# A change to a kernel

A Trainium2 kernel in Tile. Each change is traced through the code before it is run; then its result is given, and at the end why.

## The reference

~~~python
import numpy as np
import jax
import jax.numpy as jnp
def _softmax(x, axis=-1):
    return jax.nn.softmax(x, axis=axis)
def _gelu(x):
    return jax.nn.gelu(x, approximate=True)
def _silu(x):
    return jax.nn.silu(x)
def _sigmoid(x):
    return jax.nn.sigmoid(x)
def _layernorm(x, axis=-1, eps=1e-5):
    m = jnp.mean(x, axis=axis, keepdims=True)
    v = jnp.var(x, axis=axis, keepdims=True)
    return (x - m) / jnp.sqrt(v + eps)
def _scatter_add(tgt, idx, src, axis=0):
    return tgt.at[idx].add(src)
def _segment_sum(src, seg, n):
    return jax.ops.segment_sum(src, seg, n)
kernel_name = 'mk_rec_standalone_d1_rec_5d73a8'
def setup_inputs(seed: int = 0):
    np.random.seed(seed)
    _w = jnp.asarray
    def _rec_inputs():
        import jax
        import jax.numpy as jnp
        _rk = jax.random.key(seed)
        r_feat = -0.000292821 + 1.00034 * jax.random.normal(jax.random.fold_in(_rk, 1), (16384, 256), jnp.float32)
        r_bids = jax.random.randint(jax.random.fold_in(_rk, 2), (16384,), 0, 8, jnp.int32)
        return r_feat, r_bids
    r_feat, r_bids = _rec_inputs()
    def _L0_rec_setup():
        import jax, jax.numpy as jnp
        import numpy as np
        B = 8
        LMAX = 3072
        IN_DIM = 256
        RED = 8
        EPS = 1e-05
        NEG = -1000000000.0
        key = jax.random.key(seed)
        ks = jax.random.split(key, 8)
        N = 16384
        d = IN_DIM
        dqk = d // RED
        feat = jax.random.normal(ks[0], (N, d), jnp.float32)
        bids = jnp.sort(jax.random.randint(ks[1], (N,), 0, B)).astype(jnp.int32)
        s = 1.0 / np.sqrt(d)
        Wq = jax.random.normal(ks[2], (d, dqk), jnp.float32) * s
        Wk = jax.random.normal(ks[3], (d, dqk), jnp.float32) * s
        Wv = jax.random.normal(ks[4], (d, d), jnp.float32) * s
        Wt = jax.random.normal(ks[5], (d, d), jnp.float32) * s
        gamma = jnp.ones((d,), jnp.float32)
        beta = jnp.zeros((d,), jnp.float32)
        return {'feat': feat, 'bids': bids, 'Wq': Wq, 'Wk': Wk, 'Wv': Wv, 'Wt': Wt, 'gamma': gamma, 'beta': beta}
    _L0_rec_all = _L0_rec_setup()
    _L0_rec_in = {k: v for k, v in _L0_rec_all.items() if k in ('Wq', 'Wk', 'Wv', 'Wt', 'gamma', 'beta', )}
    del _L0_rec_all
    return {
        "r_feat": r_feat,
        "r_bids": r_bids,
        "L0_rec_Wq": _L0_rec_in["Wq"],
        "L0_rec_Wk": _L0_rec_in["Wk"],
        "L0_rec_Wv": _L0_rec_in["Wv"],
        "L0_rec_Wt": _L0_rec_in["Wt"],
        "L0_rec_gamma": _L0_rec_in["gamma"],
        "L0_rec_beta": _L0_rec_in["beta"],
    }
def reference(r_feat, r_bids, L0_rec_Wq, L0_rec_Wk, L0_rec_Wv, L0_rec_Wt, L0_rec_gamma, L0_rec_beta):
    import jax
    import jax.numpy as jnp
    def _L0_rec_ref(feat, bids, Wq, Wk, Wv, Wt, gamma, beta):
        import jax, jax.numpy as jnp
        import numpy as np
        B = 8
        LMAX = 3072
        IN_DIM = 256
        RED = 8
        EPS = 1e-05
        NEG = -1000000000.0
        N, d = feat.shape
        q = feat @ Wq
        k = feat @ Wk
        v = feat @ Wv
        starts = jnp.searchsorted(bids, jnp.arange(B, dtype=bids.dtype))
        pos = jnp.arange(N, dtype=bids.dtype) - starts[bids]
        def pad(x):
            return jnp.zeros((B, LMAX, x.shape[-1]), x.dtype).at[bids, pos].set(x)
        qp, kp, vp = (pad(q), pad(k), pad(v))
        mask = jnp.zeros((B, LMAX), bool).at[bids, pos].set(True)
        scores = jnp.einsum('bld,bmd->blm', qp, kp)
        scores = jnp.where(mask[:, None, :], scores, NEG)
        attn = jax.nn.softmax(scores, axis=-1)
        rp = jnp.einsum('blm,bmd->bld', attn, vp)
        r = rp[bids, pos]
        t = r @ Wt
        mu = t.mean(axis=0)
        var = t.var(axis=0)
        tn = (t - mu) / jnp.sqrt(var + EPS) * gamma + beta
        return feat + jax.nn.relu(tn)
    y = _L0_rec_ref(r_feat, r_bids, L0_rec_Wq, L0_rec_Wk, L0_rec_Wv, L0_rec_Wt, L0_rec_gamma, L0_rec_beta)
    return y
~~~

## The kernel

This version passes the check below. Parts that the changes do not touch are left out, as marked.

~~~python
from contextlib import ExitStack
import concourse.bass as bass
import concourse.tile as tile
from concourse import mybir
from concourse.bass import ds, ts
from concourse.masks import make_identity
from concourse._compat import with_exitstack
F32 = mybir.dt.float32
I32 = mybir.dt.int32
BF16 = mybir.dt.bfloat16
F16 = mybir.dt.float16
F8 = mybir.dt.float8e4
# ... lines 13 to 17 left out
P = 128
NB = 8
# ... lines 20 to 22 left out
CH = 512
CT = CH // P
CAP = (LMAX // CH + 1) * CH
FT = 6
FW = FT * P
# ... lines 28 to 43 left out
):
    nc = tc.nc
    N, D = feat.shape
    DQ = wq.shape[1]
    J = N // P
    DH = D // P
    assert J == P and N == P * J and DH == 2 and DQ == 32
    const = ctx.enter_context(tc.tile_pool(name="const", bufs=1))
# ... lines 52 to 56 left out
    ident = const.tile([P, P], F32, name="ident")
# ... lines 58 to 64 left out
    eps_t = const.tile([P, 1], F32, name="eps_t")
    nc.vector.memset(eps_t, EPS)
    ridx = const.tile([P, J], I32, name="ridx")
    with ExitStack() as att:
        keep = att.enter_context(tc.tile_pool(name="keep", bufs=1))
# ... lines 70 to 74 left out
        wvt = keep.tile([P, DH, D], F32, name="wvt")
        with ExitStack() as prep:
            pp = prep.enter_context(tc.tile_pool(name="prep", bufs=1))
# ... lines 78 to 104 left out
            irow = pp.tile([P, P], F32, name="irow")
# ... lines 106 to 113 left out
            shift = pp.tile([P, P], F32, name="shift")
# ... lines 115 to 156 left out
            sel = pp.tile([NB, P], F32, name="sel")
# ... lines 158 to 190 left out
            def tmp(name):
                return pp.tile([P, J], F32, name=name)
# ... lines 193 to 227 left out
            gbase = pp.tile([P, NB], F32, name="gbase")
# ... lines 229 to 253 left out
            edge = pp.tile([P, 2, NB], F32, name="edge")
            for side, (a, c) in enumerate(((0, -LMAX), (LMAX - 1, -1))):
                at, at2 = tmp(f"at{side}"), tmp(f"at2{side}")
# ... lines 257 to 268 left out
            zrow = pp.tile([P, NB], F32, name="zrow")
# ... lines 270 to 284 left out
        seg = att.enter_context(tc.tile_pool(name="seg", bufs=1))
        work = att.enter_context(tc.tile_pool(name="work", bufs=2))
# ... lines 287 to 291 left out
        acc = seg.tile([P, CT, D], F32, name="acc")
        den = seg.tile([P, CT], F32, name="den")
        nmax = seg.tile([P, CT], F32, name="nmax")
        for b in range(NB):
# ... lines 296 to 315 left out
            with tc.tile_pool(name=f"psA{b}", bufs=2, space=PSUM) as psA:
                with tc.For_i(0, n_chunks) as c:
# ... lines 318 to 326 left out
                    xT = work.tile([P, DH, CH], F32, tag="xT", name=f"xT{b}")
# ... lines 328 to 401 left out
    GT = 8
    fin = ctx.enter_context(tc.tile_pool(name="fin", bufs=1))
    io = ctx.enter_context(tc.tile_pool(name="io", bufs=3))
    psF = ctx.enter_context(tc.tile_pool(name="psF", bufs=1, space=PSUM))
    tt = [fin.tile([P, GT, D], F32, name=f"tt{g}") for g in range(J // GT)]
    stat = {k: fin.tile([P, D], F32, name=k) for k in ("mean", "scale")}
# ... lines 408 to 419 left out
    ps_m = psF.tile([P, 2, D], F32, name="ps_m")
# ... lines 421 to 434 left out
    for g in range(J // GT):
        nc.vector.tensor_tensor(tt[g], tt[g], over_tokens(stat["mean"]), ALU.subtract)
        sq = io.tile([P, GT, D], F32, tag="y", name=f"sq{g}")
# ... lines 438 to 442 left out
    nc.vector.tensor_mul(stat["scale"], stat["scale"], gamma_bc)
# ... lines 444 to 449 left out
        nc.vector.tensor_tensor(y, tt[g], over_tokens(stat["scale"]), ALU.mult)
# ... lines 451 to 453 left out
ENGINES = ("PE", "ACT", "DVE", "POOL", "SP")
RINGS = {"POOL": 48, "SP": 40, "ACT": 16}
class Op:
    __slots__ = (
        "n", "eng", "emit", "dma", "when", "seq", "waits", "needed", "bit", "val",
        "know", "slot", "loose", "carrier", "quiet",
    )
class Program:
    def __init__(self, nc):
# ... lines 463 to 473 left out
        self.loose, self.done = nc.alloc_semaphore("of_rows"), nc.alloc_semaphore("groups_done")
# ... lines 475 to 504 left out
        o.eng, o.emit, o.dma, o.when = eng, emit, dma, self.when
# ... lines 506 to 605 left out
    def values_of_waits(self):
# ... lines 607 to 627 left out
        done, at = set(), {e: 0 for e in ENGINES}
        moved = True
        while moved:
            moved = False
            for e, ops in order.items():
                while at[e] < len(ops) and all(d.carrier in done for d in ops[at[e]].waits):
# ... lines 634 to 636 left out
        for e, ops in order.items():
            assert at[e] == len(ops), (e, at[e], len(ops), [(d.eng, d.n) for d in ops[at[e]].waits])
        return order
    def run(self):
# ... lines 641 to 662 left out
        def stream(eng):
            ops = order[eng]
            def go(e):
                k = 0
                while k < len(ops):
# ... lines 668 to 672 left out
                    end = k
# ... lines 674 to 689 left out
        self.pg, self.when = pg, when
    def __enter__(self):
        self.old, self.pg.when = self.pg.when, self.when
    def __exit__(self, *_):
        self.pg.when = self.old
class Fast(Program):
    def given(self, e, k):
        return _Given(self, (e, k))
    def mm(self, out, lhsT, rhs, start=True, stop=True):
        return self.op(
            "PE", lambda e: e.matmul(out, lhsT, rhs, start=start, stop=stop, skip_group_check=True),
            [lhsT, rhs], [out],
        )
    def tr(self, out, in_, ident):
        return self.op("PE", lambda e: e.transpose(out, in_, ident), [in_, ident], [out])
    def act(self, out, in_, func, bias=0.0, scale=1.0):
        more = [x for x in (bias, scale) if not isinstance(x, (int, float))]
        return self.op(
            "ACT", lambda e: e.activation(out, in_, func, bias=bias, scale=scale), [in_, *more], [out]
        )
    def copy(self, eng, out, in_):
        if eng == "ACT":
            return self.op("ACT", lambda e: e.copy(out, in_), [in_], [out])
        return self.op(eng, lambda e: e.tensor_copy(out, in_), [in_], [out])
    def tt(self, out, a, b, op, eng="DVE"):
        return self.op(eng, lambda e: e.tensor_tensor(out, a, b, op), [a, b], [out])
    def ts(self, out, a, s1, op0, s2=None, op1=ALU.bypass, accum=None, eng="DVE"):
        more = [x for x in (s1, s2) if x is not None and not isinstance(x, (int, float))]
        outs = [out] if accum is None else [out, accum]
        return self.op(
            eng,
            lambda e: e.tensor_scalar(
                out, a, s1, s2, op0, op1, accum_out=accum, **({"saturate": False} if out.dtype == F8 else {})
            )
            if accum is not None
            else e.tensor_scalar(out, a, s1, s2, op0, op1),
            [a, *more], outs,
        )
    def stt(self, out, a, s, b, op0, op1, accum=None):
        more = [s] if not isinstance(s, (int, float)) else []
        outs = [out] if accum is None else [out, accum]
        return self.op(
            "DVE",
            lambda e: e.scalar_tensor_tensor(out, a, s, b, op0, op1, accum_out=accum)
            if accum is not None
            else e.scalar_tensor_tensor(out, a, s, b, op0, op1),
            [a, b, *more], outs,
        )
    def red(self, out, in_, op=ALU.add):
        return self.op("DVE", lambda e: e.tensor_reduce(out, in_, AX.X, op), [in_], [out])
    def scan(self, out, a, b):
        return self.op(
            "DVE", lambda e: e.tensor_tensor_scan(out, a, b, 0.0, ALU.mult, ALU.add), [a, b], [out]
        )
    def recip(self, out, in_):
        return self.op("DVE", lambda e: e.reciprocal(out, in_), [in_], [out])
    def tr32(self, out, in_):
        return self.op("DVE", lambda e: e.transpose(out, in_), [in_], [out])
    def set(self, eng, out, value):
        return self.op(eng, lambda e: e.memset(out, value), [], [out])
# ... lines 750 to 757 left out
    def dma(self, queue, out, in_, after=()):
        return self.op(queue, lambda e: e.dma_start(out, in_), [in_], [out], dma=True, after=after)
# ... lines 760 to 777 left out
def fast_path(nc, feat, bids, wq, wk, wv, wt, gamma, beta, out, bad):
    N, D = feat.shape
    DQ = wq.shape[1]
    J = N // P
    DH = D // P
    assert J == P and N == P * J and DH == 2 and DQ == 32
    GT = 8
    NG = J // GT
    NL = NB + 1
    TT = NB * FT
    TS = TT - 2
    EDGE = (NB - 2) * FW + 4 * P
    QA, QB = 4 * P, 2 * P
    pg = Fast(nc)
# ... lines 792 to 794 left out
    end = start
    plan = []
    def at(name, shape, dtype, off):
        h = nc.alloc_sbuf_tensor_at(name, shape, dtype, offset=off)
        pg.place(h, "SB", off, mybir.dt.size(dtype))
        return h
    def new(name, shape, dtype=F32):
        nonlocal end
        size = mybir.dt.size(dtype)
        for d in shape[1:]:
            size *= d
        plan.append((name, shape, dtype, end))
        h = at(name, shape, dtype, end)
        end += size + -size % 32
        return h
    def many(name, n, w=1):
        return cut(new(name, [P, n * w]), *[w] * n)
    def cut(h, *widths):
        ends = [sum(widths[: i + 1]) for i in range(len(widths))]
        return [h[:, x - w : x] for x, w in zip(ends, widths)]
    def addr(h):
        return pg.where[h.name][1]
    def slot_of(e, u):
        return e * FT + u - (2 if e else 0)
    def tiles_of(e):
        return FT if e else 4
    rooms = [new(f"room{i}", [P, GT, D]) for i in range(5)]
    xs = new("xs", [P, TS, D])
    hot = new("hot", [P, NG // 2, GT, P], F8)
    SQ = 4
    tk = new("tk", [P, TS + SQ, D])
    sq = [tk[:, TS + i, :] for i in range(SQ)]
    vs, k = [None] * 2, [None] * 2
    at_end = addr(tk) + TS * D * 4
    pb = new("pb", [P, FT, QB])
    vs[1] = new("vs1", [P, FT, D + 1])
    at_scores = end
# ... lines 832 to 841 stand in the diff
    it16 = new("it16", [P, FT * P], F16)
    irow, jc, turn_of = new("irow", [P, P]), new("jc", [P, FT]), new("turn_of", [1, NG])
# ... lines 844 to 875 stand in the diff
    cnt7, ew = new("cnt7", [P, 2, 2]), new("ew", [P, 2, FT])
    hc, s7 = new("hc", [P, NG // 2]), new("s7", [P, 2, 2])
    mask, idx = new("mask", [P, TT]), new("idx", [P, TT + LT], I32)
    reads_r, rdens = new("reads_r", [P, TT]), new("rdens", [P, TT])
    rid_f, one_b = new("rid_f", [P, 2, LT]), new("one_b", [P, 1], BF16)
# ... lines 881 to 889 stand in the diff
    we = new("we", [P, P])
    tmp_at = addr(tk) + (3 * FT - 4) * D * 4
    tmp_end = addr(tk) + TS * D * 4
    def tmp(name, shape, dtype=F32):
        nonlocal tmp_at
        size = mybir.dt.size(dtype)
        for d in shape[1:]:
            size *= d
        h = at(name, shape, dtype, tmp_at)
        tmp_at += size + -size % 32
        assert tmp_at <= tmp_end
        return h
    wv_sb, wt_sb, wvT = tmp("wv_sb", [P, DH, D]), tmp("wt_sb", [P, DH, D]), tmp("wvT", [P, DH, D])
    zt = tmp("zt", [P, D])
    b_i, bs_i = (tmp(x, [P, J], I32) for x in ("b_i", "bs_i"))
    tri, onesb, sm, sa, sc_ = (
        tmp("tri", [P, P], BF16), tmp("onesb", [P, P], BF16), tmp("sm", [P, P]), tmp("sa", [P, P]),
        tmp("sc", [P, P]),
    )
    dif, shf = tmp("dif", [P, P], BF16), tmp("shf", [P, P], BF16)
    bs_f, own0, own1, neg = (tmp(x, [P, J]) for x in ("bs_f", "own0", "own1", "neg"))
    nwi, wfl = tmp("nwi", [P, 2], I32), tmp("wfl", [P, 2])
# ... lines 912 to 918 stand in the diff
    b_f, tok, same, own = (tmp(x, [P, J]) for x in ("b_f", "tok", "same", "own"))
    lose, row = (tmp(x, [P, J]) for x in ("lose", "row"))
    pci = tmp("pci", [P, 1], I32)
    st_bc, st_lo, st_hi = (tmp(x, [P, NB]) for x in ("st_bc", "st_lo", "st_hi"))
    at1, at2 = tmp("at1", [P, J]), tmp("at2", [P, J])
    at_h = tmp("at_h", [P, J], BF16)
    pos, below, above = tmp("pos", [P, J]), tmp("below", [P, J]), tmp("above", [P, J])
    row_i = tmp("row_i", [P, J], I32)
    g16, gcmp = tmp("g16", [1, NG]), tmp("gcmp", [1, NB, NG])
    gcmp2 = at("gcmp2", [1, NB, NG], F32, addr(row))
    from_, past = tmp("from_", [1, 10]), tmp("past", [1, 10])
    tcmp, tcmp2 = tmp("tcmp", [1, 10, NG]), tmp("tcmp2", [1, 10, NG])
    grp, parts_i = tmp("grp", [1, NB]), tmp("parts_i", [P, 1], I32)
    assert end >= at_lists + 8192
    room.enter_context(nc.sbuf_tensor("arena", [P, (end - start + 31) // 4], F32))
# ... lines 934 to 938 left out
    ps_s, ps_o, ps_m = bank[0:4], bank[4:6], bank[6:8]
    turn = [0]
    def nb():
        turn[0] += 1
        return ps_m[turn[0] % 2]
    ORDER = (0, 1, 2, 3, 4, 5, 6, 15, 14, 13, 12, 7, 8, 9, 10, 11)
    t_rows = nc.dram_tensor("t_rows", [NB * FW, D], F32, kind="Internal").ap()
    row_of = nc.dram_tensor("row_of", [N, 1], I32, kind="Internal").ap()
    edge_of = nc.dram_tensor("edge_of", [N], BF16, kind="Internal").ap()
    def over_j(x, n=NB):
        return x.unsqueeze(2).to_broadcast([P, n, J])
    def over_e(x, n=NB):
        return x.unsqueeze(1).to_broadcast([P, n, J])
# ... lines 952 to 955 left out
    pg.dma("SP", b_i[:], bids2)
    pg.dma("SP", w4[:, :, 0:DQ], wq.rearrange("(h p) m -> p h m", p=P))
    pg.dma("SP", w4[:, :, 3 * DQ : 4 * DQ], wk.rearrange("(h p) m -> p h m", p=P))
    pg.dma("ACT", wv_sb[:], wv.rearrange("(h p) m -> p h m", p=P))
    pg.dma("ACT", wt_sb[:], wt.rearrange("(h p) m -> p h m", p=P))
    pg.iota(irow[:], [[1, P]], 0)
    pg.iota(pcol[:], [[0, 1]], 1)
    pg.set("POOL", zt[:], 0.0)
    pg.iota(pci[:], [[0, 1]], 1)
    pg.iota(ecol[:], [[1, NB]], 0)
    pg.iota(it16[:], [[1, FT * P]], 0)
    pg.iota(rcol[:], [[P, FT]], 1)
    pg.iota(tok[:], [[1, J]], J)
    pg.set("DVE", ones[:], 1.0)
    pg.set("DVE", onesb[:], 1.0)
    pg.set("DVE", one_b[:], 1.0)
    pg.set("DVE", bs_i[96:P, :], -1)
    pg.ts(tri[:], irow[:], pcol[:], ALU.is_gt)
    pg.ts(pm[:], pcol[:], float(PS), ALU.is_lt)
    pg.ts(shf[:], irow[:], pcol[:], ALU.subtract, 1.0, ALU.is_equal)
    pg.stt(dif[:], irow[:], pcol[:], shf[:], ALU.is_equal, ALU.subtract)
    pg.ts(dl[:, :, J : J + 1], pcol[:].unsqueeze(1).to_broadcast([P, 2, 1]), 0.0, ALU.is_gt, float(J), ALU.mult)
    pg.ts(nwi[:, 0:1], pci[:], -1, ALU.mult)
    pg.tt(nwi[:, 0:1], nwi[:, 0:1], pci[:], ALU.bitwise_and)
    pg.copy("DVE", wfl[:, 0:1], nwi[:, 0:1])
    pg.tt(wfl[:, 1:2], pcol[:], wfl[:, 0:1], ALU.subtract)
# ... lines 982 to 984 left out
    def blank(h):
        for b in bank[h]:
            pg.copy(
                "ACT", b[:].rearrange("p (n c) -> p n c", n=4), ones[:].unsqueeze(1).to_broadcast([P, 4, P])
            )
    def zero_rows(e):
        n = tiles_of(e)
        pg.copy(
            "ACT", xs[:, slot_of(e, 0) : slot_of(e, 0) + n, :], zt[:].unsqueeze(1).to_broadcast([P, n, D])
        )
    zero_rows(0)
    blank(slice(4, 6))
    pg.dma("SP", bs_i[0 : P - PS, :], bids2[PS:P, :])
    pg.set("POOL", reads_r[:], 0.0)
# ... lines 999 to 1012 stand in the diff
        n = hi - lo
        ps = ps or nb()
        last = lm[:, lo:hi, J - 1 : J].rearrange("p e x -> p (e x)")
        pg.mm(ps[:, 0:n], tri[:], last)
        pg.mm(ps[:, n : 2 * n], onesb[:], last)
        def first():
            pg.copy("DVE", cbeg[:, lo:hi], ps[:, 0:n])
        def then():
            pg.copy("DVE", n_bc[:, lo:hi], ps[:, n : 2 * n])
            pg.ts(n_1[:, lo:hi], ps[:, n : 2 * n], 1.0, ALU.max)
        def last_():
            up = min(hi, NB)
            pg.ts(armf[:, lo:up], n_bc[0:1, lo:up], 4.0 * P, ALU.is_ge)
            pg.stt(tiles_i[:, lo:up], n_bc[0:1, lo:up], 5.0 * P, armf[:, lo:up], ALU.is_ge, ALU.add)
        return first, then, last_
    def spread(e, ps=None, eng="ACT"):
        b = (ps or nb())[:, QB : QB + J]
        pg.mm(b, dif[:], lm[:, e, :], start=True, stop=False)
        pg.mm(b, shf[:], lm[:, e, J - 1 : J].to_broadcast([P, J]), start=False, stop=True)
        pg.copy(eng, dl[:, e % 2, 0:J], b)
    def list_tests(e, T, part=None):
# ... lines 1034 to 1037 left out
        if e < NB:
            at_ = e * FT
            pg.ts(mask[:, at_ : at_ + T], rcol[:, 0:T], n_1[:, e : e + 1], ALU.is_ge, NEG, ALU.mult)
            pg.ts(reads_r[:, at_ : at_ + T], rcol[:, 0:T], n_bc[:, e : e + 1], ALU.is_lt)
    came = {}
    def list_half(e, h, ps):
# ... lines 1044 to 1046 left out
        for t in range(n):
            c = 3 * h + t
            pg.mm(pc[:, t, :], ge[:, e % 2, c * P : (c + 1) * P], dl[:, e % 2, 0 : J + 1])
        def finish():
            for t in range(n):
                c = 3 * h + t
                pg.ts(
                    junk[t % 2][:], pc[:, t, 0:J], rcol[:, c : c + 1], ALU.is_le, None, ALU.add,
# ... lines 1055 to 1060 left out
            for t in range(3 * h, 3 * h + n):
                if e < NB:
                    came[e] = pg.gather(
                        xs[:, slot_of(e, t), :], feat, idx[:, at_ + t : at_ + t + 1], N, track=False
                    )
        return finish
    def present(e, t):
        return ExitStack() if t < 4 else pg.given(e, t - 4)
# ... lines 1069 to 1246 left out
    pg.copy("DVE", st_bc[:], sB[:, 0:NB])
    pg.ts(st_lo[:], st_bc[:], -float(LMAX), ALU.add)
    pg.ts(st_hi[:], st_bc[:], float(LMAX), ALU.add)
    pg.ts(rc[:], n_bc[:, 0:1], float(P), ALU.min, 1.0, ALU.max)
    pg.recip(rc[:], rc[:])
    def owners(e):
        pg.ts(own1[:], b_f[:], float(e), ALU.is_equal)
        pg.stt(own1[:], tok[:], st_lo[:, e : e + 1], own1[:], ALU.is_ge, ALU.mult)
        pg.stt(own1[:], tok[:], st_hi[:, e : e + 1], own1[:], ALU.is_lt, ALU.mult)
        pg.stt(lose[:], tok[:], st_bc[:, e : e + 1], same[:], ALU.is_lt, ALU.mult)
        pg.tt(lose[:], lose[:], own1[:], ALU.mult)
        pg.tt(own1[:], own1[:], lose[:], ALU.subtract)
        pg.scan(lm[:, e, 0:J], ones[:], own1[:])
    bx = [bank[0], bank[1]]
    def turned(t):
        for h in range(DH):
            pg.tr(bx[h][:, t * P : (t + 1) * P], xs[:, t, h * P : (h + 1) * P], ident[:])
# ... lines 1264 to 1266 left out
    pg.ts(negx[:], xsum[:], rc[:], ALU.mult, -1.0, ALU.mult)
    wv_wt(0)
    turned(1)
    for h in range(DH):
        pg.mm(sA[:, 0:1], w4[:, h, :], negx[:, h : h + 1], start=(h == 0), stop=(h == 1))
# ... lines 1272 to 1281 left out
    pg.ts(cqk[:], sA[:, 0:1], -1.0, ALU.mult)
# ... lines 1283 to 1289 left out
    h1()
    last_()
    for e in range(2, NB):
        pg.dma(
            "SP", xs[:, slot_of(e, 0) : slot_of(e, 0) + FT, :], zt[:].unsqueeze(1).to_broadcast([P, FT, D]),
            [came[1]],
        )
    pg.dma(
# ... lines 1298 to 1303 stand in the diff
    pg.set("POOL", ridl[:], NB * FW)
    pg.set("POOL", crow[:], 30000)
    for i, g in enumerate(ORDER):
        pg.set("POOL", turn_of[:, g : g + 1], float(i + 1))
    values(0, 0)
    scores(0, 0, range(4))
    values(0, 1)
# ... lines 1311 to 1317 stand in the diff
            if work:
                work.pop(0)()
    def everyone():
        def a():
            pg.tt(m3[:], over_e(b_f[:]), over_j(ecol[:]), ALU.is_equal)
        def b():
            pg.tt(w3[:], m3[:], over_j(st_bc[:]), ALU.mult)
        def c():
            by_token(pos[:], w3[:])
            pg.tt(pos[:], tok[:], pos[:], ALU.subtract)
        def d():
# ... lines 1329 to 1331 left out
            pg.tt(lose[:], neg[:], below[:], ALU.subtract)
# ... lines 1333 to 1345 left out
    def numbers():
        T2 = 4 + FT
        def by_e(x):
            return x.unsqueeze(2).to_broadcast([1, NB, NG])
        def by_g(x):
            return x.unsqueeze(1).to_broadcast([1, NB, NG])
        def by_t(x):
            return x.unsqueeze(2).to_broadcast([1, T2, NG])
        def all_g(x):
            return x.unsqueeze(1).to_broadcast([1, T2, NG])
        def a():
            pg.ts(g16[:], irow[0:1, 0:NG], float(GT * P), ALU.mult)
            pg.tt(gcmp[:], by_e(st_hi[0:1, :]), by_g(g16[:]), ALU.is_gt)
            pg.ts(g16[:], g16[:], float(GT * P), ALU.add)
# ... lines 1360 to 1363 left out
        def c():
            pg.set("DVE", past[:], float(N))
            pg.copy("DVE", from_[:, 0:4], idx[0:1, 0:4])
            pg.copy("DVE", from_[:, 4:10], idx[0:1, FT : 2 * FT])
            pg.copy("DVE", past[:, 0:3], idx[0:1, 1:4])
            pg.copy("DVE", past[:, 4:9], idx[0:1, FT + 1 : 2 * FT])
        def d():
            pg.tt(tcmp[:], all_g(g16[:]), by_t(from_[:]), ALU.is_gt)
            pg.ts(past[:], past[:], float(GT * P), ALU.add)
            pg.tt(tcmp2[:], by_t(past[:]), all_g(g16[:]), ALU.is_ge)
        def f():
            pg.tt(tcmp[:], tcmp[:], tcmp2[:], ALU.mult)
            for lo, hi in ((0, 4), (4, T2)):
                pg.tt(
                    tcmp[:, lo:hi, :], tcmp[:, lo:hi, :],
                    gcmp[:, lo // 4 : lo // 4 + 1, :].to_broadcast([1, hi - lo, NG]), ALU.mult,
# ... lines 1380 to 1389 left out
        def i():
            pg.copy("DVE", armf[:, 1:NB], tiles_i[:, 1:NB])
# ... lines 1392 to 1394 left out
        def j():
            pg.ts(over[:, 0:1], n_bc[:, 0:1], 4.0 * P, ALU.is_ge)
            pg.ts(over[:, 1:NB], n_bc[:, 1:NB], float(FW), ALU.is_ge)
            pg.ts(over[:, NB:NL], n_bc[:, NB:NL], float(LW), ALU.is_ge)
        return [a, b, c, d, f, g, h, i, j]
    def tables():
        def a():
            pg.ts(frow[:], ecol[:], float(FW), ALU.mult)
            pg.stt(gbase[:], frow[:], 1.0, cbeg[:, 0:NB], ALU.subtract, ALU.add)
            pg.tt(w3[:], lm[:, 0:NB, 0:J], over_j(gbase[:]), ALU.add)
        def b():
            pg.tt(w3[:], w3[:], o3[:], ALU.mult)
        def c():
            by_token(row[:], w3[:])
            pg.ts(at1[:], own[:], 30000.0, ALU.mult)
            pg.tt(row_i[:], row[:], at1[:], ALU.add)
            pg.dma("SP", row_of.rearrange("(p j) x -> p (j x)", j=J), row_i[:])
# ... lines 1412 to 1420 stand in the diff
            pg.stt(off[:], parts_i[:], -float(LMAX) / (2 * NB), off[:], ALU.mult, ALU.add)
            pg.stt(
                pick[:, 0:NB], irow[:, 0:NB], e8[:], st_bc[:], ALU.is_equal, ALU.mult, accum=first_p[:]
            )
            pg.tt(off[:], off[:], first_p[:], ALU.add)
            pg.ts(first_p[:], off[:], 0.0, ALU.is_lt, 4.0 * N, ALU.mult)
            pg.tt(cidx[:], off[0:32, :], first_p[0:32, :], ALU.add)
            pg.ts(eof[:, 0:1], e8[:], float(FW), ALU.mult)
            pg.ts(eof[:, 1:2], e8[:], float(FW), ALU.mult, float(FW), ALU.add)
            pg.ts(parts_i[:], pci[:], 2 * NB - 1, ALU.bitwise_and)
            pg.copy("DVE", emod[:], parts_i[:])
            pg.ts(parts_i[:], pci[:], 6 * NB, ALU.bitwise_and)
            pg.ts(later[:, 0:1], parts_i[:], float(2 * NB), ALU.is_ge)
            pg.ts(later[:, 1:2], parts_i[:], float(4 * NB), ALU.is_ge)
            pg.ts(ehot[:], parts_i[:], float(6 * NB), ALU.is_ge, 99.0, ALU.mult)
            pg.tt(ehot[:], ehot[:], emod[:], ALU.add)
            pg.gather(crow[:], row_of, cidx[:], N)
        def g():
            pg.ts(cown[:], crow[:], eof[0:32, 0:1], ALU.is_ge)
            pg.stt(cown[:], crow[:], eof[0:32, 1:2], cown[:], ALU.is_lt, ALU.mult)
            pg.stt(cown[:], crow[:], 1.0, cown[:], ALU.add, ALU.mult)
            pg.ts(cdiag[:], irow[0:32, 0 : 2 * NB], emod[0:32, :], ALU.is_equal, cown[:], ALU.mult)
            ps = nb()
            pg.mm(ps[:, 0 : 2 * NB], ones[0:32, :], cdiag[:])
            e_ps = ps[:, 0 : 2 * NB].rearrange("p (s e) -> p s e", s=2)
            pg.ts(edge[:], e_ps, 0.0, ALU.is_equal)
            pg.stt(zrow[:], frow[:], 1.0, n_bc[:, 0:NB], ALU.add, ALU.add)
            for side in range(2):
                pg.tt(edge[:, side, :], edge[:, side, :], zrow[:], ALU.mult)
            pg.tt(edge[:], edge[:], e_ps, ALU.add)
            pg.stt(
                pick[:], irow[:, 0 : 2 * NB], emod[:], edge[:].rearrange("p s e -> p (s e)"),
                ALU.is_equal, ALU.mult, accum=ecf[:],
            )
            pg.ts(zrow[:, 0:1], ecf[:], float(EDGE), ALU.is_gt, float(N), ALU.mult)
            pg.stt(eidx[:], ecf[:], 1.0, zrow[:, 0:1], ALU.subtract, ALU.add)
        def counts():
            pg.red(wc[:], hc[:])
            pg.ts(first_p[:], later[:, 0:1], -1.0, ALU.mult, 1.0, ALU.add)
            pg.ts(we[:], ones_n[:], wc[:], ALU.mult, first_p[:], ALU.mult)
            for side in range(2):
                for i in range(2):
                    pg.ts(s7[:, side, i : i + 1], emod[:], float(side * NB + NB - 1 - i), ALU.is_equal)
            ps = nb()
            pg.mm(ps[:, 0:4], we[:], s7[:].rearrange("p s i -> p (s i)"))
            pg.ts(cnt7[:].rearrange("p s i -> p (s i)"), ps[:, 0:4], float(N), ALU.mult)
            for i in (1, 0):
                e, lo = NB - 1 - i, 4 * i
                pg.ts(e7[:], edge[:, :, e], float(e * FW + 1), ALU.subtract)
                for side in range(2):
                    pg.ts(
                        ew[:, side, lo:FT], rcol[:, lo:FT], e7[:, side : side + 1], ALU.is_equal,
                        cnt7[:, side, i : i + 1], ALU.mult,
                    )
                weights = reads_r[:, e * FT + lo : (e + 1) * FT]
                for side in range(2):
                    pg.tt(weights, weights, ew[:, side, lo:FT], ALU.add)
        def h():
            pg.ts(at1[:], b_f[:], 99.0, ALU.subtract)
            pg.tt(at2[:], at1[:], below[:], ALU.mult)
            pg.stt(at1[:], at1[:], float(NB), above[:], ALU.add, ALU.mult)
            pg.stt(
                at_h[:].rearrange("p (i b) -> p b i", i=GT), at2[:].rearrange("p (b i) -> p b i", i=GT), 99.0,
                at1[:].rearrange("p (b i) -> p b i", i=GT), ALU.add, ALU.add,
# ... lines 1485 to 1498 stand in the diff
        for t in range(LT):
            pg.gather(ridl[:, t : t + 1], row_of, idxo[:, t : t + 1], N)
        for t in range(LT):
            pg.gather(xl[:, t, :], feat, idx[:, TT + t : TT + t + 1], N, track=False)
    ps_d = [ps_o[t % 2][:, 384 + t * 2 * FT : 384 + (t + 1) * 2 * FT] for t in range(LT)]
    def doubles(t):
        if t == 0:
            for i in range(2):
                pg.ts(rid_f[:, i, :], ridl[:], -float((NB - 2 + i) * FW), ALU.add)
        for i in range(2):
            pg.ts(ge[:, i, :], it16[:], rid_f[:, i, t : t + 1], ALU.is_equal)
    def doubled(t):
        for m in range(2 * FT):
            pg.mm(ps_d[t][:, m : m + 1], ge[:, m // FT, m % FT * P : (m % FT + 1) * P], one_b[:])
    def weigh():
        last_two = reads_r[:, (NB - 2) * FT : TT]
        for t in range(LT):
            pg.tt(last_two, last_two, ps_d[t], ALU.add)
    def one_hot():
        C = NG // 2
        def part(c):
            def go():
                x = eb[c % 2]
                for r in range(2):
                    pg.dma(
                        "SP", x[64 * r : 64 * r + 64, :],
                        edge_of[ORDER[2 * c + r] * GT * P : (ORDER[2 * c + r] + 1) * GT * P].unsqueeze(0).to_broadcast(
                            [64, GT * P]
                        ),
                    )
            def end():
                pg.ts(
                    hot[:, c, :, :].rearrange("e i (a b) -> e i a b", a=GT),
                    eb[c % 2][:].rearrange("e (a i b) -> e i a b", a=GT, i=GT), ehot[:], ALU.is_equal,
                    None, ALU.add, accum=hc[:, c : c + 1],
                )
            return go, end
# ... lines 1536 to 1542 left out
    feat3 = feat.rearrange("(g p i) d -> g p i d", p=P, i=GT)
    out3 = out.rearrange("(g p i) d -> g p i d", p=P, i=GT)
    def group_in(i, after=()):
        pg.dma("SP", fb[i % NF][:], feat3[ORDER[i]], after)
    def repeated(t):
        pg.act(rsq[:], tl[:, t, :], AF.Square)
        pg.tt(acc[:, 0, :], acc[:, 0, :], tl[:, t, :], ALU.add)
# ... lines 1550 to 1563 left out
    for e in range(NB - 1):
# ... lines 1565 to 1574 left out
        for u in range(FT):
# ... lines 1576 to 1618 left out
            if u == 0:
                if ahead < NB:
                    second()
                if e == NB - 2:
                    for t in range(LT):
                        pg.gather(tl[:, t, :], t_rows[0 : (NB - 2) * FW, :], ridl[:, t : t + 1], (NB - 2) * FW)
                    group_in(5)
# ... lines 1626 to 1629 left out
                xt_rest(n)
                project(n, 0)
                if e:
                    scores(e, 1, None)
            if u == 3:
                project(n, 1)
                pg.set("DVE", spot2[:], 0.0)
                scores(n, 0, range(4))
# ... lines 1638 to 1643 stand in the diff
            ready = []
            if e > 2 and beside:
                beside.pop(0)()
            if u < tiles_of(e):
                lag.append((e, u))
            for _ in range(0 if e == 0 else 2 if u % 2 else 1):
                if lag:
                    square(*lag[0])
                    ready.append(lag.pop(0))
            if e == 0 and u in (1, 5):
                pg.copy("ACT", spot[:], ones[:, 0:1])
            if (e, u) in EARLY:
                group_in(EARLY.index((e, u)))
            if e == NB - 2 and u == 4:
                pg.gather(ecat[:, 0, :], t_rows[0:EDGE, :], eidx[:], EDGE)
# ... lines 1659 to 1662 left out
            if e == 4 and u == 3:
                pg.set("POOL", tk[:, TS - 2 : TS, :], 0.0)
            if e == 5 and u == 3:
                pg.register("POOL", "writes", writes[:], 16 * (6 * NB + LT), 16 * (4 * NB + LT - 1))
                pg.register("POOL", "lastg", lastg[:], NG, 1)
                pg.register("POOL", "third", third_l[:], 1)
                for e_ in range(NB):
                    pg.register("POOL", ("g", e_), upto[0:1, e_ : e_ + 1], NG, 1)
                    for t_ in range(4 if e_ < 2 else 0):
                        x = 4 * e_ + t_
                        pg.register("POOL", ("t", e_, t_), upto_t[0:1, x : x + 1], NG, 1)
                    if e_:
# ... lines 1675 to 1690 stand in the diff
            moments(*ready.pop())
        attended(e, u)
        if u == 0:
            repeated_too()
        if u == 1:
            scores(e, 1, None)
        for x in ready:
# ... lines 1698 to 1710 stand in the diff
    group_in(9)
    for u in (4, 5):
# ... lines 1713 to 1737 stand in the diff
            pg.mm(unit_banks[n][:], ident[:], unit(*first_units[n]), start=True, stop=False)
    first_in(0, 2)
    blocks = []
    for e_ in range(NB):
        for lo in (0, 2, 4)[0 : 3 if e_ else 2]:
            m = slot_of(e_, lo)
            blocks.append((e_, lo, tk[:, m : m + 2, :], xs[:, m : m + 2, :]))
    for lo, hi in ((0, 2), (2, LT)):
        blocks.append((0, 0, tl[:, lo:hi, :], xl[:, lo:hi, :]))
    turned_rows = [at(f"turned_rows{i}", [P, DH, 2, P], F32, addr(eb[i])) for i in range(2)]
    def forth(n):
        e, lo, y, _ = blocks[n]
        into, w = bank[4 + n % 2], y.shape[1]
        for t in range(w):
            with present(e, lo + t):
                for h in range(DH):
                    at0 = (h * 2 + t) * P
                    pg.tr(into[:, at0 : at0 + P], y[:, t, h * P : (h + 1) * P], ident[:])
    def cut_off(n):
        e, lo, y, _ = blocks[n]
        into, w = bank[4 + n % 2], y.shape[1]
        with present(e, lo):
            for h in range(DH):
                pg.act(
                    turned_rows[n % 2][:, h, 0:w, :],
                    into[:, h * 2 * P : (h * 2 + w) * P].rearrange("p (t c) -> p t c", t=w), AF.Relu,
                    bias=of_channel[:, DH + h : DH + h + 1], scale=of_channel[:, h : h + 1],
                )
            free = pg.when is None
        if not free:
            pg.copy("ACT", spot[:], ones[:, 0:1])
    def back(n):
        e, lo, y, x = blocks[n]
        into, w = bank[6], y.shape[1]
        for t in range(w):
            with present(e, lo + t):
                for h in range(DH):
                    at0 = (t * 2 + h) * P
                    pg.tr(into[:, at0 : at0 + P], turned_rows[n % 2][:, h, t, :], ident[:])
    def joined(n):
        e, lo, y, x = blocks[n]
        into, w = bank[6], y.shape[1]
        with present(e, lo):
            pg.tt(y, x, into[:, 0 : w * D].rearrange("p (t d) -> p t d", t=w), ALU.add)
# ... lines 1782 to 1822 stand in the diff
    done = pg.done
    def finish(w):
        pg.op("SP", lambda e: e.sem_inc(done, 1), [], [], after=[w])
    stores, counted = [], 0
    all_units = [(i, x) for i in range(NG) for x in range(0, GT, 2)]
    AHEAD = 4
    def by_scalar(i, x):
        return x in ((2, 6) if i == 0 else (6,))
    def produce(n):
# ... lines 1832 to 1835 left out
        begun = (i, x) in first_units
        if by_scalar(i, x) and not begun:
            pg.mm(pf[:], ident[:], unit(i, x), start=True, stop=False)
        for u in range(2):
            pg.mm(
                pf[:, u * D : (u + 1) * D], hot[:, i // 2, x + u, :], y3[:, i % 2, :],
# ... lines 1842 to 1852 left out
    for c in range(NG // 2):
        for r in range(2):
            i = 2 * c + r
            for s_, step in enumerate(steps_of(i)):
                n, x = i * (GT // 2) + s_, 2 * s_
# ... lines 1858 to 1866 left out
                if by_scalar(i, x):
                    pg.copy("ACT", unit(i, x), pf[:])
                elif (i, x) in first_units:
                    pg.copy("DVE", unit(i, x), pf[:])
# ... lines 1871 to 1892 left out
    def stored(key):
        pg.op("POOL", lambda x: (x.wait_ge(done, 1), x.wait_ge(done, pg.regs[("POOL", key)])), [], [])
# ... lines 1895 to 1909 left out
    pg.op("POOL", lambda x: (x.wait_ge(done, 1), x.wait_ge(done, pg.regs[("POOL", "lastg")])), [], [])
# ... lines 1911 to 1919 left out
    nc.gpsimd.wait_ge(pg.loose, pg.regs[("POOL", "writes")])
# ... lines 1921 to 1967 left out
~~~

## The check

Each version is built for the chip and then run in the instruction-level simulator with its race detector on. The run must end, and the outputs must be finite and agree with the reference within bounds. A version can fail by a data race, a semaphore race, a deadlock, NaN or inf, wrong values, a read of memory that it has not written, or a refusal by the build. The simulator fills memory that was never written with NaN and refuses most reads of bytes that still belong to an earlier tile. Tile gives a tile its slot at its first write; tiles of one tag take their slots in the order in which the code first writes them, while other ready work may be reordered; a deadlock over slots is found when the kernel is built. The race detector takes semaphore waits and drains, with what follows from them, as order. Queue order serves between TensorE's matmuls and transposes, except in the row-tile case below; on another engine it does not order a compute instruction's write after an earlier compute instruction's read, whatever the distance. It also counts as data races, when nothing orders them, two engines on one PSUM bank and 32-partition quadrant, reads included; two matmuls from different row tiles of one tiling mode into one bank and quadrant; and two Pool instructions in which different Q7 cores both read or both write the same 16 partitions, the cores being counted from each operand's start partition. A wait on an engine's compute instruction covers its earlier compute instructions. Most reads of SBUF or PSUM bytes last written under another tensor's name are refused, padding included.

## Change 1, to the kernel above

~~~diff
--- before.py
+++ after.py
@@ -832,10 +832,10 @@
     q, k[1] = new("q", [P, FT * P]), new("k1", [P, 2, P])
     pa = new("pa", [P, 4, FT, P])
     at_values = end
-    k[0] = new("k0", [P, 2, P])
-    w4, wvt = new("w4", [P, DH, P]), new("wvt", [P, DH, D])
-    xT = new("xT", [P, DH, FT * P])
     vs[0] = new("vs0", [P, FT, D + 1])
+    k[0], w4 = new("k0", [P, 2, P]), new("w4", [P, DH, P])
+    at_turned = end
+    wvt, xT = new("wvt", [P, DH, D]), new("xT", [P, DH, FT * P])
     at_lists = end
     lm, dl = new("lm", [P, NL, J], BF16), new("dl", [P, 2, J + 2], BF16)
     ge = new("ge", [P, 2, FT * P], BF16)
@@ -844,32 +844,31 @@
     crow, cown, cidx = new("crow", [32, 1], I32), new("cown", [32, 1]), new("cidx", [32, 1], I32)
     cdiag = new("cdiag", [32, 2 * NB])
     free_at = [addr(x) for x in rooms] + [at_lists]
-    for x in (at_values, at_scores):
-        free_at += [x, x + 8192]
-    free_at += [at_end + 8192, at_end]
+    free_at += [at_values, at_turned, at_scores, at_scores + 8192, at_end + 8192, at_end]
+    assert at_turned >= at_values + 8192 and at_lists >= at_turned + 8192
     NF = len(free_at)
     fb = [at(f"f{i}", [P, GT, D], F32, x) for i, x in enumerate(free_at)]
     ident, ones = new("ident", [P, P]), new("ones", [P, P])
     ones_n = new("ones_n", [P, P])
     acc = new("acc", [P, 2, D])
-    by_reads = new("by_reads", [P, 3, P])
-    junk = [at(f"junk{i}", [P, P], F32, addr(by_reads) + i * P * 4) for i in range(2)]
+    junk2 = new("junk2", [P, 2, P])
+    junk = [at(f"junk{i}", [P, P], F32, addr(junk2) + i * P * 4) for i in range(2)]
+    E2 = 2 * NB
+    yT = at("yT", [P, DH, 2, 4, E2], BF16, addr(junk2))
+    ident_b = new("ident_b", [P, P], BF16)
     ecat = new("ecat", [P, 2, D])
     xl, tl = new("xl", [P, LT, D]), new("tl", [P, LT, D])
     eb = [new("eb0", [P, GT * P], BF16), new("eb1", [P, GT * P], BF16)]
-    sel = at("sel", [P, FT, P], F32, addr(eb[0]))
-    sel6 = at("sel6", [P, 2, P], F32, addr(eb[0]) + FT * P * 4)
-    st_t = at("st_t", [P, 2 * D], F32, addr(eb[0]))
-    ss = at("ss", [P, 2 * D], F32, addr(eb[1]))
-    yh = at("yh", [P, D], BF16, addr(by_reads))
+    sel = at("sel", [P, FT, E2], F32, addr(eb[0]))
+    sel6 = at("sel6", [P, 2, E2], F32, addr(eb[0]) + FT * E2 * 4)
     y3 = at("y3", [P, 2, D], BF16, addr(acc))
-    ye = at("ye", [P, D], F32, addr(acc) + 1024)
     pcol, pm, emod, ehot, wc, e8, off, first_p = many("cols", 8)
-    cqk, rc, eps_t, spot, spot2, odd, ecf, by_quarter, of_channel = cut(
-        new("more_cols", [P, 15]), 1, 1, 1, 1, 1, 1, 1, 4, 4
+    cqk, rc, eps_t, spot, spot2, odd, ecf, by_reads, of_channel, gb, sums_of, v4 = cut(
+        new("more_cols", [P, 26]), 1, 1, 1, 1, 1, 1, 1, 3, 4, 4, 4, 4
     )
+    ye = new("ye", [P, DH, E2])
     cbeg, n_bc, n_1, over, cnt_f = many("by_list", 5, NL)
-    v8, s8, zrow, gbase, frow = many("by_segment", 5, NB)
+    zrow, gbase, frow = many("by_segment", 3, NB)
     ecol, rcol = new("ecol", [P, NB]), new("rcol", [P, FT])
     later, e7, eof, xsum, negx = many("pairs", 5, 2)
     rsq = at("rsq", [P, D], F32, addr(ecat) + 1024)
@@ -881,9 +880,6 @@
     eidx, ridl, idxo = cut(new("places", [P, 1 + 2 * LT], I32), 1, LT, LT)
     armf = new("armf", [1, NB])
     upto, tiles_i, writes, lastg, third_l, upto_t = cut(new("numbers", [1, 2 * NB + 13], I32), NB, NB, 1, 1, 1, 10)
-    gb = new("gb", [P, 2, 32])
-    gt_, bt_ = gb[:, 0, 0:NB], gb[:, 1, 0:NB]
-    ss8 = new("ss8", [P, 2, NB])
     good = at("good", [P, TT], F32, addr(mask))
     edge = new("edge", [P, 2, NB])
     pick = new("pick", [P, 2 * NB])
@@ -912,7 +908,6 @@
     less, hit1, hit2, popc, stv, lowp = (
         tmp(x, [P, NB]) for x in ("less", "hit1", "hit2", "popc", "stv", "lowp")
     )
-    graw = tmp("graw", [P, 2, 32])
     o3 = tmp("o3", [P, NB, J], BF16)
     m3, w3 = tmp("m3", [P, NB, J], BF16), tmp("w3", [P, NB, J])
     own_b = tmp("own_b", [P, J], BF16)
@@ -999,14 +994,9 @@
     pg.set("POOL", eps_t[:], EPS)
     pg.set("POOL", ones_n[:], 1.0 / N)
     pg.set("POOL", rdens[:], 1.0)
-    pg.set("POOL", graw[:], 0.0)
     pg.set("POOL", acc[:], 0.0)
     for i in range(2):
         pg.set("POOL", vs[i][:, :, D : D + 1], 1.0)
-    for i in range(4):
-        s = slice(32 * i, 32 * i + NB)
-        pg.dma("SP", graw[s, 0, :], gamma.rearrange("(c i) -> c i", i=32))
-        pg.dma("SP", graw[s, 1, :], beta.rearrange("(c i) -> c i", i=32))
     def cast_bids():
         pg.copy("DVE", b_f[:], b_i[:])
     def prefix(lo, hi, ps=None):
@@ -1298,6 +1288,9 @@
         "SP", t_rows[4 * P : FW, :].rearrange("(t p) d -> p t d", p=P),
         zt[:].unsqueeze(1).to_broadcast([P, FT - 4, D]),
     )
+    for i, x in enumerate((gamma, beta)):
+        for h in range(DH):
+            pg.dma("SP", gb[:, DH * i + h : DH * i + h + 1], x[h * P : (h + 1) * P].unsqueeze(1))
     for x in (xl, tl, ecat):
         n = x.shape[1]
         pg.dma("SP", x[:], zt[:].unsqueeze(1).to_broadcast([P, n, D]))
@@ -1311,7 +1304,6 @@
     mark(ps_o[0])
     pg.copy("ACT", spot[:], ones[:, 0:1])
     owners(2)
-    pg.tr32(gb[:].rearrange("p s i -> p (s i)"), graw[:].rearrange("p s i -> p (s i)"))
     work = []
     def slot(n=1):
         for _ in range(n):
@@ -1412,9 +1404,6 @@
         def near():
             pg.ts(parts_i[:], pci[:], NB - 1, ALU.bitwise_and)
             pg.copy("DVE", e8[:], parts_i[:])
-            pg.ts(parts_i[:], pci[:], 5, ALU.arith_shift_right)
-            pg.copy("DVE", first_p[:], parts_i[:])
-            pg.ts(by_quarter[:], irow[:, 0:4], first_p[:], ALU.is_equal)
             pg.ts(parts_i[:], pci[:], NB, ALU.bitwise_and)
             pg.ts(off[:], parts_i[:], (LMAX - 1) / NB, ALU.mult)
             pg.ts(parts_i[:], pci[:], 2 * NB, ALU.bitwise_and)
@@ -1485,14 +1474,13 @@
             )
             pg.dma("SP", edge_of.rearrange("(p j) -> p j", j=J), at_h[:])
         def i():
-            ed = edge[:].rearrange("p s e -> p (s e)").unsqueeze(1).to_broadcast([P, NB, 2 * NB])
+            ed = edge[:].rearrange("p s e -> p (s e)")
             for e in (NB - 1, NB - 2):
                 for u in range(0 if e == NB - 1 else 4, FT):
                     x = sel[:, u, :] if e == NB - 1 else sel6[:, u - 4, :]
-                    pg.ts(
-                        x.rearrange("p (r c) -> p r c", r=NB), ed, float(e * FW + 1), ALU.subtract,
-                        rcol[:, u : u + 1], ALU.is_equal,
-                    )
+                    pg.ts(x, ed, float(e * FW + 1), ALU.subtract, rcol[:, u : u + 1], ALU.is_equal)
+            pg.copy("ACT", ident_b[:], ident[:])
+            pg.set("POOL", yT[:], 0.0)
         return [a, b, c, near, h, g], i, counts
     def others():
         pg.ts(idxo[:], idx[:, TT : TT + LT], float(LMAX), ALU.add)
@@ -1638,6 +1626,8 @@
             if u == 4:
                 scores(n, 0, range(4, 6))
             if u == 5:
+                if e == NB - 2:
+                    group_in(6)
                 values(n, 2)
             for x in ready:
                 moments(*x)
@@ -1675,16 +1665,27 @@
                         pg.register("POOL", e_, tiles_i[0:1, e_ : e_ + 1], 2)
     slot(99)
     e = NB - 1
-    b_e, sums = ps_m
+    b_e, sums = ps_m[0][:, 0 : DH * E2], ps_m[1][:, 0 : 2 * DH]
     for x in lag:
         square(*x)
         ready.append(x)
-    def choose_rows(u):
-        with present(e, u):
-            pg.mm(b_e[:, 0:D], sel[:, u, :], tk[:, slot_of(e, u), :], start=(u == 0), stop=False)
-    def choose_ahead(u):
-        with present(e - 1, u):
-            pg.mm(b_e[:, 0:D], sel6[:, u - 4, :], tk[:, slot_of(e - 1, u), :], start=False, stop=False)
+    def chosen(rows, which, start=False, stop=False):
+        for h in range(DH):
+            pg.mm(
+                b_e[:, h * E2 : (h + 1) * E2], rows[:, h * P : (h + 1) * P], which, start=start and h == 0, stop=stop
+            )
+    def choose_rows(u, stop=False):
+        chosen(tk[:, slot_of(e, u), :], sel[:, u, :], stop=stop)
+    def summed(rows, s, weights, start=False, stop=False):
+        for h in range(DH):
+            pg.mm(
+                sums[:, DH * s + h : DH * s + h + 1], rows[:, h * P : (h + 1) * P], weights,
+                start=start and h + s == 0, stop=stop,
+            )
+    def sum_rows(u, stop=False):
+        weights = by_reads[:, u - 3 : u - 2]
+        summed(tk[:, slot_of(e, u), :], 0, weights, stop=stop)
+        summed(sq[(e * FT + u) % SQ], 1, weights, stop=stop)
     for u in range(4):
         attend(e, u)
         if u == 3:
@@ -1698,13 +1699,10 @@
             moments(*x)
         ready = [(e, u)]
         if u == 1:
-            for t in range(3, FT):
-                m = e * FT + t
-                pg.ts(by_reads[:, t - 3, :], ones_n[:], reads_r[:, m : m + 1], ALU.mult)
+            pg.tt(by_reads[:], reads_r[:, e * FT + 3 : (e + 1) * FT], ones_n[:, 0:3], ALU.mult)
         if u == 2:
             pg.act(ecat[:, 1, :], ecat[:, 0, :], AF.Square)
         if u == 0:
-            group_in(6)
             group_in(7)
         if u == 1:
             group_in(8)
@@ -1713,25 +1711,26 @@
         attend(e, u)
         mark(ps_s[3])
         attended(e, u)
-    pg.mm(sums[:], we[:], ecat[:].rearrange("p s d -> p (s d)"), start=True, stop=False)
-    for u in (4, 5):
-        m = e * FT + u
-        with present(e, u):
-            pg.mm(sums[:, 0:D], by_reads[:, u - 3, :], tk[:, slot_of(e, u), :], start=False, stop=False)
-            pg.mm(sums[:, D : 2 * D], by_reads[:, u - 3, :], sq[m % SQ], start=False, stop=False)
-    pg.mm(sums[:], ones_n[:], acc[:].rearrange("p s d -> p (s d)"), start=False, stop=False)
-    m = e * FT + 3
-    pg.mm(sums[:, 0:D], by_reads[:, 0, :], tk[:, slot_of(e, 3), :], start=False, stop=False)
-    pg.mm(sums[:, D : 2 * D], by_reads[:, 0, :], sq[m % SQ], start=False, stop=True)
-    for u in range(4):
+    group_in(10)
+    for s_ in range(2):
+        summed(ecat[:, s_, :], s_, we[:, 0:1], start=True)
+    chosen(ecat[:, 0, :], ident[:, 0:E2], start=True)
+    for u in range(3):
         choose_rows(u)
     for u in (4, 5):
-        choose_rows(u)
-        choose_ahead(u)
-    pg.mm(b_e[:, 0:D], ident[:], ecat[:, 0, :], start=False, stop=True)
+        with present(e - 1, u):
+            chosen(tk[:, slot_of(e - 1, u), :], sel6[:, u - 4, :])
+    for s_ in range(2):
+        summed(acc[:, s_, :], s_, ones_n[:, 0:1])
+    for u in (4, 5):
+        with present(e, u):
+            sum_rows(u)
+            choose_rows(u)
+    sum_rows(3, True)
+    choose_rows(3, True)
     def unit(i, x):
         return fb[i % NF][:, x : x + 2, :].rearrange("p t d -> p (t d)")
-    first_units = [(i, x) for i in range(2) for x in range(0, GT, 2)][0:5]
+    first_units = [(i, x) for i in range(2) for x in range(0, GT, 2)][0:3]
     unit_banks = bank[0:4] + bank[7:8]
     def first_in(lo, hi):
         for n in range(lo, hi):
@@ -1782,41 +1781,33 @@
     pg.set("POOL", y3[:], 0.0)
     forth(0)
     forth(1)
-    first_in(2, 4)
-    group_in(10)
     group_in(11)
-    pg.tr32(st_t[:], sums[:])
-    first_in(4, 5)
-    mq = st_t[:].rearrange("p (s c i) -> p s c i", s=2, i=32)[:, :, :, 0:1].rearrange("p s c i -> p s (c i)")
-    pg.tt(v8[:], mq[:, 0, :], mq[:, 0, :], ALU.mult)
-    pg.tt(v8[:], mq[:, 1, :], v8[:], ALU.subtract)
-    pg.ts(v8[:], v8[:], 0.0, ALU.max)
-    pg.act(s8[:], v8[:], AF.Sqrt, bias=eps_t[:])
-    pg.recip(s8[:], s8[:])
-    pg.tt(ss8[:, 0, :], s8[:], gt_, ALU.mult)
-    pg.tt(v8[:], mq[:, 0, :], ss8[:, 0, :], ALU.mult)
-    pg.tt(ss8[:, 1, :], bt_, v8[:], ALU.subtract)
-    pg.tr32(
-        ss[:].rearrange("p (c i) -> p c i", i=32),
-        ss8[:].rearrange("p s e -> p (s e)").unsqueeze(2).to_broadcast([P, 2 * NB, 32]),
-    )
-    scale, shift = ss[:, 0:D], ss[:, D : 2 * D]
-    four = pick[:].rearrange("p (c k) -> p c k", k=4)
-    pg.tt(
-        four, ss8[:].rearrange("p s (h k) -> p (s h) k", k=4), by_quarter[:].unsqueeze(1).to_broadcast([P, 4, 4]),
-        ALU.mult, "POOL",
-    )
-    pg.tt(four[:, :, 0:2], four[:, :, 0:2], four[:, :, 2:4], ALU.add, "POOL")
-    pg.tt(of_channel[:].unsqueeze(2), four[:, :, 0:1], four[:, :, 1:2], ALU.add, "POOL")
+    mean, var, scale, shift = sums_of[:, 0:DH], v4[:, 0:DH], of_channel[:, 0:DH], of_channel[:, DH : 2 * DH]
+    pg.copy("DVE", sums_of[:], sums)
+    pg.tt(var, mean, mean, ALU.mult)
+    pg.tt(var, sums_of[:, DH : 2 * DH], var, ALU.subtract)
+    pg.ts(var, var, 0.0, ALU.max)
+    pg.act(v4[:, DH : 2 * DH], var, AF.Sqrt, bias=eps_t[:])
+    pg.recip(v4[:, DH : 2 * DH], v4[:, DH : 2 * DH])
+    pg.tt(scale, v4[:, DH : 2 * DH], gb[:, 0:DH], ALU.mult)
+    pg.tt(var, mean, scale, ALU.mult)
+    pg.tt(shift, gb[:, DH : 2 * DH], var, ALU.subtract)
+    for h in range(DH):
+        pg.ts(
+            ye[:, h, :], b_e[:, h * E2 : (h + 1) * E2], scale[:, h : h + 1], ALU.mult, shift[:, h : h + 1], ALU.add
+        )
+    twice = ye[:].unsqueeze(2).to_broadcast([P, DH, 2, E2])
+    pg.ts(yT[:, :, :, 0, :], twice, 0.0, ALU.max)
+    pg.stt(ye[:], ye[:], 0.0, yT[:, :, 0, 0, :], ALU.max, ALU.subtract)
+    pg.copy("DVE", yT[:, :, :, 1, :], twice)
+    pg.tt(yT[:, :, :, 2, :], twice, yT[:, :, :, 1, :], ALU.subtract)
     cut_off(0)
-    pg.tt(ye[:], b_e[:, 0:D], scale, ALU.mult)
-    pg.tt(ye[:], ye[:], shift, ALU.add)
-    pg.ts(yh[:], ye[:], 0.0, ALU.max, later[:, 0:1], ALU.mult)
-    pg.stt(ye[:], ye[:], 0.0, yh[:], ALU.max, ALU.subtract)
-    pg.ts(yh[:], ye[:], later[:, 1:2], ALU.mult)
-    for r in range(2):
-        h = slice(64 * r, 64 * r + 64)
-        pg.tt(y3[h, r, :], ye[h, :], yh[h, :], ALU.subtract)
+    y_rows = ps_m[0][:, D : 2 * D]
+    for h in range(DH):
+        pg.mm(y_rows[:, h * P : (h + 1) * P], yT[:, h, :, :, :].rearrange("p d k r -> p (d k r)"), ident_b[:])
+    first_in(2, 3)
+    pg.copy("ACT", y3[0:64, 0, :], y_rows[0:64, :])
+    pg.copy("DVE", y3[64:P, 1, :], y_rows[64:P, :])
     cut_off(1)
     for t in range(LT):
         pg.gather(tl[:, t, :], t_rows, ridl[:, t : t + 1], NB * FW)
~~~

### Trace

1. Hunks in order.
- 832: `vs[0]` moves first after `at_values`; new mark `at_turned` before `wvt`, `xT`.
- 844: `free_at` swaps `at_values + 8192` for `at_turned`; `by_reads` becomes three columns; new `junk2`, `yT` (alias of `junk2`), `ident_b`, `ye`, `gb`, `sums_of`, `v4`; `sel`, `sel6` narrow to 16 columns.
- 881, 912, 999, 1311, 1412: `graw`, `ss8`, `by_quarter`, one transpose and eight DMAs go.
- 1298: four SP DMAs fill `gb`.
- 1485: `sel` written at width 16; ACT writes `ident_b`; POOL zeroes `yT`.
- 1638, 1698: `group_in(6)` moves to e = 6, u = 5; `by_reads` comes from one `tt`.
- 1675, 1713: `b_e` is `bank[6][:, 0:32]`, `sums` is `bank[7][:, 0:4]`; new accumulation order; `group_in(10)` earlier; `first_units` 5 to 3.
- 1782: per-channel statistics, `yT`, matmuls into `bank[6][:, 256:512]`, ACT and DVE copies into `y3`.

2. Layout. `vs0` is 6·257·4 = 6168, padded to 6176; `k0` and `w4` are 1024 each; total 8224 ≥ 8192. `wvt` 2048 + `xT` 6144 = 8192. Both asserts hold. `more_cols` widths: 7 + 3 + 16 = 26. Space: `junk2` 1024 replaces 1536, `ident_b` adds 256, `ye` 128, `more_cols` grows 64 to 128, while `gb` (256), `ss8` (64) and two `by_segment` columns go. The total shrinks.

3. `fb` slots. NF = 5 + 1 + 6 = 12. `fb[5]` is `at_lists`; `fb[6]` covers `vs0`, `k0`, `w4` up to byte 8192 of 8224; `fb[7]` covers `wvt`, `xT`. Does `group_in(6)` at e = 6, u = 5 destroy live data? `project(n, 1)` and `scores(n, 0, ...)` are written at u = 3 and 4, before it, and segment 7 has parity 1, so by the naming it uses `vs[1]`, `k[1]`. Segment 6's attention on `vs[0]` at u = 5 and the bodies of `project`, `values` and `attend` are left out. `values(n, 2)` follows the load; `wvt` and `xT` lie in `fb[7]`, outside the loaded bytes, and `group_in(7)` stays in the last loop. `pg.dma` declares `[out]`, and `at` registers each address with `pg.place`; the wait rules themselves are left out. No fault is shown by the printed lines.

4. `yT` over `junk`. `yT` is 2·2·4·16·2 = 512 bytes, exactly `junk0`. `pg.set("POOL", yT[:], 0.0)` sits in `i`. Could `junk[0]` be rewritten later, leaving slot k = 3 (written only by the memset) under another name? The call site of `i` is left out. `hc`'s `end` writes `hot`, not `junk`; the only printed writer is `finish` in `list_half`. `i` also writes `sel` over `eb[0]`, so it must follow the `one_hot` reads of `eb`, which places it late, but the order against the last `list_half` is not printed. Open, not shown faulty.

5. `gb` DMAs: source `x[h*128:(h+1)*128].unsqueeze(1)` is [128, 1] fp32 onto one column, four columns for i, h in {0, 1}: `DH*i + h` = 0..3. Gamma is columns 0:2, beta 2:4, as read by `gb[:, 0:DH]` and `gb[:, DH : 2 * DH]`. Same dtype, so SP is a legal queue.

6. Written-bits in bank 7. The Trainium skill, "PSUM — Partial Sum Buffer", states that a first matmul clears the bits of the whole bank on the quadrants written, and a later one without the flag overwrites where the bit is clear. `summed(ecat[:, 0, :], 0, ..., start=True)`: h = 0 has `h + s == 0`, starts, M = 128, all four quadrants cleared, column 0 written. Columns 1, 2, 3 come without start and overwrite. Later `summed` calls add. Column `DH*s + h` holds channel `h*128 + p`, matching `mean = sums_of[:, 0:2]`. `we[:, 0:1]` is `wc*first_p/N`, as every column was. `first_in` now uses units 0..2, banks 0..2, so `first_in` no longer restarts bank 7.

7. Bank 6. `chosen(ecat[:, 0, :], ident[:, 0:16], start=True)`: h = 0 starts and writes columns 0:16; h = 1 overwrites 16:32. It picks `ecat` partitions 0..15. Rows u = 0..2, (6, 4), (6, 5), (7, 4), (7, 5), (7, 3) accumulate: the same eight as before. The conditional ones carry no start. All operands are fp32 with K = 128.

8. Values of `y3`. `yT` flattens (d k r) to 2·4·16 = 128 columns; the matmul with `ident_b` gives partition d·64 + k·16 + r. k = 0 is bf16(relu), k = 1 and 2 are the residual's high and low parts, k = 3 is zero, and `ehot` adds 99 for partitions with `pci & 48 == 48`. `twice` is a view of `ye`, so it sees the residual after the `stt`. The sum of three parts reproduces relu, as the old `later` masks did. `start=True` on both `y_rows` matmuls clears bits only; `b_e` was read by the `ts` ops that feed `yT`.

9. The two closing copies.
`pg.copy("ACT", y3[0:64, 0, :], y_rows[0:64, :])` reads bank 6, quadrants 0 and 1.
`pg.copy("DVE", y3[64:P, 1, :], y_rows[64:P, :])` reads bank 6, quadrants 2 and 3.
Two engines, one bank, no data dependence. The check counts bank and quadrant together, and the same skill page reports different quadrants of one bank running clean. The split at 64 closes it. Their writes to `y3` fall on disjoint partitions after the POOL memset, which declares `y3` as output.

10. Earlier and later users of bank 6. ACT's read of quadrants 0, 1 against DVE's `b_e` reads: the ACT copy waits on the matmuls, which wait on DVE's `yT` writes, and a wait covers earlier DVE instructions. The matmuls' writes at columns 256:512 are ordered after the DVE reads by the same chain. `back(0)` later writes bank 6 columns 0:512, overlapping `y_rows`, a declared write after read. `joined` reads after `back`. Neighbouring `cut_off(0)` and `cut_off(1)` read banks 4 and 5; `first_in(2, 3)` writes bank 2.

11. Removed waits. Dropping the POOL `of_channel` chain and `tr32` removes only their own producers; `cut_off` now reads `of_channel` written by DVE, declared through `more`. `produce` tests `(i, x) in first_units`, so units 3 and 4 take the ordinary path: (0, 6) is `by_scalar` and not begun, and gets its own start. Its bank choice is left out. `group_in(10)` into `at_end + 8192` moves ahead of the sums; `at_end` is 4096 bytes of `sq`, then `pb` 6144, so the slot begins inside `pb`, past `sq`, which `sum_rows` still reads. All `attend` calls precede it.

12. Weighing. No printed line gives a certain fault. Possible ones, ranked by first met: the early `group_in(6)` over `vs0`, `k0`, `w4`; a stale name on `yT`'s zero slot; a bank 6 conflict at the end. The riskiest new access is the ACT and DVE pair on bank 6, closed by the slices `[0:64]` and `[64:P]`. The forecast is a pass.

Verdict before the run: it passes the check (chance of passing: 66 in 100).

### Result

The version passed the check.

## Why change 1 passed

A near version gave wrong values:

~~~text
output 0 (16384, 256): relative error 2.183e-01 (under 2e-2 is asked for); farthest at (947, 88): 8.668238639831543 for 5.350371360778809
~~~

From that version to this one:

~~~diff
--- before.py
+++ after.py
@@ -1672,5 +1672,7 @@
     def chosen(rows, which, start=False, stop=False):
         for h in range(DH):
-            pg.mm(b_e[:, h * E2 : (h + 1) * E2], rows[:, h * P : (h + 1) * P], which, start=start, stop=stop)
+            pg.mm(
+                b_e[:, h * E2 : (h + 1) * E2], rows[:, h * P : (h + 1) * P], which, start=start and h == 0, stop=stop
+            )
     def choose_rows(u, stop=False):
         chosen(tk[:, slot_of(e, u), :], sel[:, u, :], stop=stop)
@@ -1678,5 +1680,6 @@
         for h in range(DH):
             pg.mm(
-                sums[:, DH * s + h : DH * s + h + 1], rows[:, h * P : (h + 1) * P], weights, start=start, stop=stop
+                sums[:, DH * s + h : DH * s + h + 1], rows[:, h * P : (h + 1) * P], weights,
+                start=start and h + s == 0, stop=stop,
             )
     def sum_rows(u, stop=False):
~~~

The weak place is the sharing of one PSUM bank by several accumulation groups. The Trainium skill, "PSUM — Partial Sum Buffer", gives the rule: a start clears the written-bits of the whole bank on the quadrants it writes, and a later matmul without start overwrites where the bit is clear.

`sums` holds four columns of `ps_m[1]`, and `b_e` two blocks of 16 in `ps_m[0]`. The guards `start=start and h + s == 0` and `start=start and h == 0` leave one start per bank for these groups.

In the near version `start=start` fired four times in `summed` and twice in `chosen`. The last start, on column 3, left columns 0 to 2 clear, so `summed(acc[:, s_, :], s_, ones_n[:, 0:1])` overwrote the `ecat` term of both means and of the second moment of channels 0 to 127. In `chosen`, `choose_rows(0)` overwrote the `ecat` rows in columns 0:16, the half h = 0.

The message reports relative error 2.183e-01, farthest at (947, 88). Channel 88 lies in h = 0, which both faults hit. It does not say which dominates, and a version with one guard only is not run. The skill page reports the same overwrite on trn2 with no error raised.

The trace in hindsight. The forecast was right. Steps 6 and 7 decided it: they traced one start per bank and the overwrite on clear bits. Step 12 ranked the ACT and DVE copies of bank 6 as riskiest; the near version points at the start flags instead.



Steps 3, 4 and 11 rested on left-out lines: the bodies of `project`, `values` and `attend`, the call site of `i`, and the bank choice in `produce`. Step 3 took the parity of `vs[1]` from the naming. The pass settles, in the simulator only, the early `group_in(6)`, the name on `yT`'s zero slot and the bank 6 pair.

To carry over. When a change splits a PSUM accumulation into several column groups of one bank, count the matmuls that carry `start=True` by running the loops. After the first one issued in that bank and quadrant, none may start while another group already begun there still has terms to add.
